# A change to a kernel

A Trainium2 kernel in raw Bass. Each change is traced through the code before it is run; then its result is given, and at the end why.

## The inputs

From the reference program:

~~~python
kernel_name = 'mk_gnn_ffn_d2_gnn_r8_45d8c4'
~~~

The reference program's inputs, by name, type and shape:

~~~text
x: float32 [6250, 256]
src: int32 [100000]
dst: int32 [100000]
edge_type_8: int32 [100000]
L0_gnn_W: float32 [8, 256, 256]
L0_gnn_attn_src: float32 [8, 32]
L0_gnn_attn_dst: float32 [8, 32]
L0_ffn_router_w: float32 [32, 256]
L0_ffn_router_b: float32 [32]
L0_ffn_W1: float32 [32, 256, 64]
L0_ffn_b1: float32 [32, 64]
L0_ffn_W2: float32 [32, 64, 256]
L0_ffn_b2: float32 [32, 256]
L1_gnn_weight: float32 [256, 256]
L1_gnn_attn_l: float32 [4, 64]
L1_gnn_attn_r: float32 [4, 64]
L1_ffn_Wr: float32 [256, 8]
L1_ffn_br: float32 [8]
L1_ffn_ln_g: float32 [8, 256]
L1_ffn_ln_b: float32 [8, 256]
L1_ffn_W1: float32 [8, 256, 1024]
L1_ffn_b1: float32 [8, 1024]
L1_ffn_W2: float32 [8, 1024, 256]
L1_ffn_b2: float32 [8, 256]
~~~

## The kernel

This version passes the check below. Parts that the changes do not touch are left out, as marked.

~~~python
import concourse.bass as bass
from concourse import mybir
from contextlib import ExitStack
F32 = mybir.dt.float32
I32 = mybir.dt.int32
F16 = mybir.dt.float16
BF16 = mybir.dt.bfloat16
ALU = mybir.AluOpType
ACT = mybir.ActivationFunctionType
AX = mybir.AxisListType
P = 128
N = 6250
D = 256
DC = D // P
# ... lines 15 to 20 left out
E0, F0 = 32, 64
# ... lines 22 to 48 left out
        self.eng, self.sem, self.n = eng, sem, 0
# ... lines 50 to 55 left out
        self.sem, self.ahead = stage.sem(name), ahead
# ... lines 57 to 62 left out
class Landed:
    def __init__(self, stage, name, slots, dmas=1):
        self.sems, self.step = [stage.sem(f"{name}{u}") for u in range(slots)], 16 * dmas
    def start(self, eng):
        for sem in self.sems:
            eng.sem_inc(sem, self.step)
    def slot(self, eng, i, u):
        eng.wait_ge(self.sems[u], (i + 1) * self.step)
    def all(self, eng, n):
        for u, sem in enumerate(self.sems):
            eng.wait_ge(sem, ((n - u + len(self.sems) - 1) // len(self.sems) + 1) * self.step)
# ... lines 74 to 83 left out
    def sb(self, name, shape, dt=F32, side="left"):
        return self.ctx.enter_context(self.nc.sbuf_tensor(f"{self.name}_{name}", shape, dt, side=side))
    def banks(self, n=8):
        return [self.ctx.enter_context(self.nc.psum_tensor(f"{self.name}_bank{i}", [P, 512], F32)) for i in range(n)]
    def sem(self, name):
        self.sems.append(self.nc.alloc_semaphore(f"{self.name}_{name}"))
        return self.sems[-1]
    def block(self):
        return self.ctx.enter_context(self.nc.Block())
def col(ap, start, size=1):
    out = ap[:, start:start + size] if isinstance(start, int) else ap[:, bass.ds(start, size)]
    if size == 1 and len(ap.shape) > 2:
        names = " ".join("abcd"[: len(ap.shape) - 2])
        out = out.rearrange(f"p o {names} -> p (o {names})")
    return out
# ... lines 99 to 123 left out
class Norm:
# ... lines 125 to 134 left out
    def tile_stats(self, v, ch, t0, t1):
        with v.Fori(0, (t1 - t0) // 6) as i:
            for u in range(6):
                self.nc.vector.bn_stats(col(self.k.stats, i * 6 + t0 + u), col(self.k.x, i * 6 + t0 + u)).then_inc(self.dve, 1)
        for t in range(t1 - (t1 - t0) % 6, t1):
            self.nc.vector.bn_stats(col(self.k.stats, t), col(self.k.x, t)).then_inc(self.dve, 1)
# ... lines 141 to 155 left out
    def normalise(self, v, t, u):
        self.t_ps.slot(v, t)
        self.nc.vector.tensor_scalar(self.xn[:, u, :], col(self.k.x, t), col(self.mean, t), col(self.rstd, t),
# ... lines 159 to 200 left out
def relation_rows(nc, a, k):
    with Stage(nc, "rows") as s:
# ... lines 203 to 213 left out
        NP = len(pieces)
# ... lines 215 to 233 left out
        seen, mask = s.sb("node_rows", [P, MC0, GE]), s.sb("masks", [P, MC0, 3, MW])
        fst, lst, prv = (s.sb(n, [WIN0, WK]) for n in ("first_of", "last_of", "before_of"))
        one, link, nxt = (s.sb(n, [WIN0, WK]) for n in ("one", "link", "next"))
# ... lines 237 to 254 left out
        h_ps, h_ok = Count(s, "h_in_psum", NP), Count(s, "h_kept", NP)
# ... lines 256 to 261 left out
        stored = Landed(s, "h_rows_stored", 2)
# ... lines 263 to 316 left out
        def _(sp):
# ... lines 318 to 324 left out
            with nc.allow_non_contiguous_dma(reason="the first edge of each run of 128, attention vectors"):
# ... lines 326 to 341 left out
                for t in range(NT):
                    sp.wait_ge(h_ok.sem, NP * t + NP + NP)
# ... lines 344 to 373 left out
        def _(act):
# ... lines 375 to 381 left out
            h_ok.start(act)
            for r in range(R):
# ... lines 384 to 387 left out
                nc.scalar.activation(to, got_w, ACT.Copy, scale=WS).then_inc(wt_hi, 1)
            def keep(t):
# ... lines 390 to 392 left out
                nc.scalar.activation(xh[0][:, t % 2, :], bank[t % 2][:, 0:D], ACT.Copy, scale=XS).then_inc(x_hi, 1)
            keep(0)
            act.wait_ge(v_ps, 1)
            for i in range(4):
                to, got_v = v_turned(0, i)
                nc.scalar.activation(to, got_v, ACT.Copy, scale=WS).then_inc(v_hi, 1)
            for t in range(NT):
# ... lines 400 to 405 left out
                for q, (o0, o1) in enumerate(pieces):
                    h_ps.done(act, t * NP + q)
                    o1 = min(o1, HW)
                    last = nc.scalar.activation(line_[:, o0:o1], bank[2 + q][:, 0:o1 - o0], ACT.Copy, scale=1.0 / (XS * WS))
                    if q == NP - 1:
                        last = nc.scalar.activation(k.dst_half[0][:, t, :], bank[2 + q][:, o1 - o0:o1 - o0 + R * H0], ACT.Copy, scale=DS / (XS * WS))
                    last.then_inc(h_ok.sem, 1)
        @block.vector
        def _(v):
# ... lines 415 to 417 left out
            ch.link(nc.vector.tensor_copy(k.col[:, :], col_i[:, :]))
            ch.link(nc.vector.tensor_copy(k.iota[:, :], lane[:, 0:P]))
            ch.link(nc.vector.memset(k.ones[:, :], 1.0))
            ch.link(nc.vector.tensor_scalar(k.ident[:, :], k.iota[:, :], k.col[:, 0:1], None, ALU.is_equal))
            ch.link(nc.vector.tensor_scalar(k.before[:, :], k.iota[:, :], k.col[:, 0:1], None, ALU.is_gt))
# ... lines 423 to 440 left out
            def positions():
                for j in range(2):
                    ch.link(nc.vector.tensor_scalar(lim[:, j:j + 1], k.col[0:NT, :], float(P), float(P * j), ALU.mult, ALU.add))
# ... lines 444 to 468 left out
            def groups():
                for c in range(GC):
                    ch.link(nc.vector.tensor_scalar(grp[:, c:c + 1], k.col[:, :], float(c * P), None, ALU.add))
# ... lines 472 to 493 left out
            def w_low(r):
                v.wait_ge(wt_hi, r + 1)
                to, got_w = w_turned(1, r)
                nc.vector.scalar_tensor_tensor(to, got_w, WS, w_turned(0, r)[0], ALU.mult, ALU.subtract).then_inc(wt_free, 1)
            def v_low(i):
                v.wait_ge(v_hi, 4)
                to, got_v = v_turned(1, i)
                nc.vector.scalar_tensor_tensor(to, got_v, WS, v_turned(0, i)[0], ALU.mult, ALU.subtract).then_inc(v_ok, 1)
            def x_low(t):
                v.wait_ge(x_hi, t + 1)
                nc.vector.scalar_tensor_tensor(xh[1][:, t % 2, :], bank[t % 2][:, 0:D], XS, xh[0][:, t % 2, :], ALU.mult, ALU.subtract).then_inc(norm.t_ok.sem, 1)
            def half_low(t):
                v.wait_ge(h_ok.sem, NP * t + NP + NP)
                o = HW - pieces[-1][0]
                nc.vector.scalar_tensor_tensor(k.dst_half[1][:, t, :], bank[6][:, o:o + R * H0], DS / (XS * WS), k.dst_half[0][:, t, :],
# ... lines 509 to 586 left out
        def _(pe):
# ... lines 588 to 612 left out
            def product(t, u):
                norm.t_ok.done(pe, t)
                for q, (o0, o1) in enumerate(pieces):
                    h_ok.slot(pe, t * NP + q)
# ... lines 617 to 647 left out
def attend0(nc, a, k):
    with Stage(nc, "sum") as s:
# ... lines 650 to 662 left out
        S = H0 * K18 + 2
# ... lines 664 to 721 left out
        def _(act):
            act.wait_ge(minus_ok, 2)
            def turn(n):
# ... lines 725 to 728 left out
                nc.scalar.activation(far[:, :], near[:, p, :], ACT.Abs, bias=minus[:, 0:1]).then_inc(far_ok, 1)
# ... lines 730 to 732 left out
                nc.scalar.activation(flat(hotT[:, p, :, :]), far[:, :], ACT.Relu, scale=-1.0 / DS, bias=unit[:, 0:1]).then_inc(turned, 1)
            def one_hot(m):
                if m:
                    act.wait_ge(hot_ok, m)
                for u in range(ST):
                    last = nc.scalar.activation(off[:, u * P:(u + 1) * P], k.iota[:, :], ACT.Abs, bias=k.minus_local[:, m * ST + u:m * ST + u + 1])
# ... lines 739 to 742 left out
                nc.scalar.activation(flat(hot[:, m % 3, :, :]), off[:, :], ACT.Relu, scale=-1.0, bias=k.ones[:, 0:1]).then_inc(hot_ok, 1)
# ... lines 744 to 768 left out
        def _(v):
            nc.vector.tensor_scalar(minus[:, :], k.col[:, :], -1.0, None, ALU.mult).then_inc(minus_ok, 1)
# ... lines 771 to 803 left out
            def add(g, b):
# ... lines 805 to 807 left out
                nc.vector.tensor_tensor(col(k.acc, b), sum_b[g % SG][:, 0:W0], col(k.acc, b), ALU.add).then_inc(added, 1)
# ... lines 809 to 854 left out
            def rescale(w, b):
# ... lines 856 to 860 left out
                to = col(k.acc, b)
# ... lines 862 to 908 left out
        def _(pe):
            def pick(n):
# ... lines 911 to 914 left out
                for u in range(ST):
                    for j, part_ in enumerate(k.dst_half):
                        last = nc.tensor.matmul(pick_b[n % 2][:, u * R * H0:(u + 1) * R * H0], hotT[:, n % 2, u, :], col(part_, b[u // G]), start=(j == 0), stop=(j == 1))
# ... lines 918 to 986 left out
class Route:
# ... lines 988 to 999 left out
        self.at = s.sb("at", [P, NT])
# ... lines 1001 to 1021 left out
        logits, work, at = self.logits[:, t0:t1, :], self.work[:, t0:t1, :], self.at[:, t0:t1]
# ... lines 1023 to 1033 left out
    def vector(self, v, ch):
        nc, K = self.nc, self.K
        v.wait_ge(self.iotas, 1)
        ch.link(nc.vector.tensor_scalar(self.valid[:, :], self.k.col[:, :], float(TAIL), None, ALU.is_lt))
# ... lines 1038 to 1091 left out
        self.lane_share = s.sb("lane_share", [P, n])
        self.hot_ok, self.hot_full, self.hot_used = s.sem("slots_marked"), s.sem("slots_ready"), s.sem("slots_used")
        self.steps = [range(q, min(q + 4, n)) for q in range(0, n, 4)]
    def codes(self, v, ch):
        nc = self.nc
        ch.link(nc.vector.tensor_scalar(self.valid[:, :], self.k.col[:, :], float(TAIL), None, ALU.is_lt))
        ch.link(nc.vector.tensor_copy(self.iota16[:, :], self.k.iota[:, :]))
        share = self.lane_share[:, :]
        ch.link(nc.vector.tensor_scalar(share, self.k.iota[:, 0:self.top * NT], 1.0, None, ALU.add))
        ch.link(nc.vector.reciprocal(share, share))
        ch.link(nc.vector.tensor_scalar(share, share, self.k.col[:, 0:1], None, ALU.mult))
    def slots(self, v, ch):
        nc = self.nc
        for j in range(self.top):
            ch.link(nc.vector.tensor_copy(self.place_i[:, j * NT:(j + 1) * NT], self.place[j][:, :]))
        ch.link(nc.vector.tensor_scalar(self.place_i[:, :], self.place_i[:, :], 7, None, ALU.arith_shift_right))
        ch.link(nc.vector.tensor_copy(self.first[:, :], self.place_i[:, :]))
        for j in range(self.top):
            part = slice(j * NT, (j + 1) * NT)
            ch.link(nc.vector.scalar_tensor_tensor(self.lane[:, part], self.first[:, part], float(-P), self.place[j][:, :], ALU.mult, ALU.add))
        for j in range(self.top):
            part = self.first[:, (j + 1) * NT - 1:(j + 1) * NT]
            ch.link(nc.vector.tensor_scalar(part, part, 1.0, self.valid[:, 0:1], ALU.add, ALU.mult))
            ch.link(nc.vector.tensor_scalar(part, part, -1.0, None, ALU.add))
        T = self.slot_tiles
        for b, step in enumerate(self.steps):
            if b >= 2:
                v.wait_ge(self.hot_used, b - 1)
            for q in step:
                i = q - step[0]
                nc.vector.tensor_scalar(self.hot_lane[:, b % 2, i, :], self.iota16[:, :], self.lane[:, q:q + 1], None, ALU.is_equal)
                last = nc.vector.tensor_scalar(self.hot_tile[:, b % 2, i, 0:T], self.iota16[:, 0:T], self.first[:, q:q + 1], float(q + 1), ALU.is_equal, ALU.mult)
            last.then_inc(self.hot_ok, 1)
        v.wait_ge(self.hot_used, len(self.steps))
        ch.link(nc.vector.tensor_copy(self.low[:, :], self.bank[0][:, T:2 * T]))
    def slot_lanes(self, act):
        T = self.slot_tiles
        for b, step in enumerate(self.steps):
            act.wait_ge(self.hot_ok, b + 1)
            for q in step:
                i = q - step[0]
                last = self.nc.scalar.activation(self.hot_tile[:, b % 2, i, T:2 * T], self.hot_tile[:, b % 2, i, 0:T], ACT.Copy, scale=self.lane_share[:, q:q + 1])
            last.then_inc(self.hot_full, 1)
    def slot_codes(self, out):
        T = self.slot_tiles
        return self.nc.vector.scalar_tensor_tensor(out, self.bank[0][:, 0:T], float(P), self.low[:, :], ALU.mult, ALU.add)
    def slot_rows(self, pe):
        n = self.top * NT
        for b, step in enumerate(self.steps):
            pe.wait_ge(self.hot_full, b + 1)
            for q in step:
                last = self.nc.tensor.matmul(self.bank[0][:, 0:2 * self.slot_tiles], self.hot_lane[:, b % 2, q - step[0], :], self.hot_tile[:, b % 2, q - step[0], :],
                                             start=(q == 0), stop=(q == n - 1))
            last.then_inc(self.hot_used, 1)
def moe0(nc, a, k):
    with Stage(nc, "moe0") as s:
        bank = s.banks()
        CH, AHEAD, XN = 7, 4, 8
        EQ = 4
        W1Q = E0 // EQ
        PIECES0 = DC * W1Q
        CHUNKS = NT // CH
        assert NT % CH == 0 and AHEAD * CH <= E0
        mean, rstd, var, sd, tmp = (s.sb(n, [P, NT]) for n in ("mean", "rstd", "var", "sd", "tmp"))
        route = Route(nc, s, k, E0, 1)
        w1_in, w1 = s.sb("w1_rows", [P, DC, E0, F0]), [s.sb(f"w1_{n}", [P, DC, E0, F0], F16) for n in ("high", "low")]
        route.work_in(s, bank, flat(w1_in[:, :, :, :]))
        T = route.tiles
        tile_rows = s.sb("slot_rows", [P, T + 4], I32)
        hot = [flat(r[:, :, :])[:, 0:w].bitcast(BF16).rearrange("p (b m l) -> p b m l", b=2, m=4) for r, w in ((route.total, 4 * P), (route.running, 8 * (T + 4)))]
        route.slots_in(s, T + 4, *hot)
        rows_ok = s.sem("slot_rows_ready")
        den = flat(route.work[:, :, :])[:, 0:NT * H0].rearrange("p (t h) -> p t h", h=H0)
        space = s.sb("tiles", [P, 12, D])
        y, xi = (space[:, j * 4:(j + 1) * 4, :] for j in range(2))
        xT = [space[:, 8 + 2 * j:10 + 2 * j, :].rearrange("p u f -> p (u f)").bitcast(F16).rearrange("p (u f) -> p u f", u=4) for j in range(2)]
        spare = flat(route.pick[0][:, :, :])[:, 0:4 * D].rearrange("p (u f) -> p u f", u=4)
        taken = lambda u: (xi if u < 4 else spare)[:, u % 4, :]
        assert T % 8 == 0
        xn, xnT = space[:, 0:XN, :], space[:, XN:XN + 2, :]
# ... lines 1172 to 1181 stand in the diff
        xn_ok, t_ps, t_ok, lg_ps, lg_ok = (s.sem(n) for n in ("xn_ready", "xnT_in_psum", "xnT_ready", "logits_in_psum", "logits_ready"))
# ... lines 1183 to 1189 stand in the diff
        block = s.block()
        def all_written(eng):
            for u in range(XN):
                eng.wait_ge(written[u], 16 * ((NT - u + XN - 1) // XN))
# ... lines 1194 to 1199 stand in the diff
                    pool.wait_ge(x_in[n % AHEAD], 16 * (n // AHEAD + 1) if n < CHUNKS - 1 else 16 * (n // AHEAD + 2))
                pool.wait_ge(mean_ok, t + 1)
                nc.gpsimd.tensor_tensor(k.x[:, t, :], k.x[:, t, :], x[:, n % AHEAD, u, :], ALU.add).then_inc(node_ok, 1)
            all_written(pool)
            pool.wait_ge(rows_ok, 1)
            for n in range(T + 4):
                x_ps.slot(pool, n)
                nc.gpsimd.indirect_dma_start(taken(n % 8), None, k.xn0, bass.IndirectOffsetOnAxis(tile_rows[:, n:n + 1], 0)).then_inc(tile_in[n % 8], 16)
        @block.sync
        def _(sp):
            def load_x(n):
                t0, t1 = n * CH, (n + 1) * CH
                if t1 < NT:
                    sp.dma_start(x[:, n % AHEAD, :, :], a["x"][t0 * P:t1 * P, :].rearrange("(t p) f -> p t f", p=P)).then_inc(x_in[n % AHEAD], 16)
                else:
                    sp.dma_start(x[:, n % AHEAD, 0:CH - 1, :], a["x"][t0 * P:(t1 - 1) * P, :].rearrange("(t p) f -> p t f", p=P)).then_inc(x_in[n % AHEAD], 16)
                    sp.dma_start(x[0:TAIL, n % AHEAD, CH - 1, :], a["x"][(NT - 1) * P:N, :]).then_inc(x_in[n % AHEAD], 16)
            for n in range(AHEAD):
                load_x(n)
            out_ok.start(sp)
            for c in range(CHUNKS):
                if c + AHEAD < CHUNKS:
# ... lines 1222 to 1228 stand in the diff
            sp.wait_ge(node_ok, NT)
            v = a["L0_ffn_b2"].rearrange("e h -> (e h)").rearrange("(o n) -> o n", o=1)
            sp.dma_start(flat(b2[:, :, :]), v.broadcast_to([P, v.shape[1]])).then_inc(loaded_b, 16)
            def save(i, u):
                y_ok.done(sp, i * 4 + u)
                sp.dma_start(rows(k.ys0, (i * 4 + u) * P, P), y[:, u, :]).then_inc(out_ok.sems[u], 16)
            turns(sp, T, 4, save)
            out_ok.all(sp, T)
        @block.scalar
        def _(act):
            act.dma_start(rw_n[:, :], a["L0_ffn_router_w"]).then_inc(router, 16)
            act.dma_start(rb[:, :], a["L0_ffn_router_b"].rearrange("(o e) -> o e", o=1).broadcast_to([P, E0])).then_inc(router, 16)
            act.dma_start(b1_n[:, :], a["L0_ffn_b1"]).then_inc(router, 16)
            def load_piece(i):
                c, e0 = i % DC, i // DC * EQ
                act.dma_start(w1_in[:, c, e0:e0 + EQ, :], a["L0_ffn_W1"][e0:e0 + EQ, c * P:(c + 1) * P, :].rearrange("e p h -> p e h")).then_inc(loaded, 16)
            for c in range(CHUNKS):
                part = slice(c * CH, (c + 1) * CH)
                act.wait_ge(var_ok, c + 1)
                nc.scalar.activation(sd[:, part], var[:, part], ACT.Sqrt).then_inc(sd_ok, 1)
                for t in range(c * CH, (c + 1) * CH):
                    if t >= CH and t % 2 and (t - CH) // 2 < PIECES0:
                        load_piece((t - CH) // 2)
                    if t >= NT - 4:
                        q, h = divmod(t - NT + 4, 2)
                        act.wait_ge(loaded, PIECES0 * 16)
                        nc.scalar.activation(w1[0][:, q, h * E0 // 2:(h + 1) * E0 // 2, :], w1_in[:, q, h * E0 // 2:(h + 1) * E0 // 2, :], ACT.Copy, scale=WS).then_inc(w1_hi, 1)
                    act.wait_ge(t_ps, t + 1)
                    if t >= 2:
                        act.wait_ge(lg_ps, t - 1)
                    nc.scalar.activation(xnT[:, t % 2, :], bank[t % 2][:, 0:D], ACT.Copy).then_inc(t_ok, 1)
            route.slot_lanes(act)
            act.wait_ge(route_ok, 1)
            for n in (x_hi, h_ok, y_ok):
                n.start(act)
            def columns(t, u):
                x_ps.done(act, t)
                nc.scalar.activation(xT[0][:, u, :], x_bank(u)[:, 0:D], ACT.Copy, scale=XS).then_inc(x_hi.sem, 1)
            for u in range(4):
                columns(u, u)
            with act.Fori(0, T // 4) as i:
# ... lines 1270 to 1276 stand in the diff
                    y_add.done(act, i * 4 + u)
                    nc.scalar.activation(y[:, u, :], y[:, u, :], ACT.Relu).then_inc(y_ok.sem, 1)
        @block.vector
        def _(v):
            ch = Chain(v, dve)
            ch.link(nc.vector.tensor_scalar(den, k.acc[:, :, D:W0], 1e-12, None, ALU.add))
            ch.link(nc.vector.reciprocal(den, den))
            def finish(t):
                if t < NT:
                    m = k.x[:, t, :].rearrange("p (h d) -> p h d", h=H0)
                    nc.vector.tensor_tensor(m, m, den[:, t, :].rearrange("p (h o) -> p h o", o=1).broadcast_to([P, H0, HD0]), ALU.mult).then_inc(mean_ok, 1)
            def stats(t):
                v.wait_ge(node_ok, t + 1)
                nc.vector.bn_stats(k.stats[:, t, :], k.x[:, t, :]).then_inc(stat_ok, 1)
            def variance(c):
                part = slice(c * CH, (c + 1) * CH)
                v.wait_ge(stat_ok, (c + 1) * CH)
                moments(nc, ch, *(k.stats[:, part, i] for i in (1, 2, 4, 5)), mean[:, part], var[:, part], tmp[:, part])
                v.sem_inc(var_ok, 1)
            def scales(c):
                part = slice(c * CH, (c + 1) * CH)
                v.wait_ge(sd_ok, c + 1)
                rsqrt_newton(nc, ch, rstd[:, part], tmp[:, part], var[:, part], sd[:, part])
            def normalise(t):
                if t >= XN:
                    v.wait_ge(t_ps, t - XN + 1)
                    v.wait_ge(written[t % XN], 16 * (t // XN))
                nc.vector.tensor_scalar(xn[:, t % XN, :], k.x[:, t, :], mean[:, t:t + 1], rstd[:, t:t + 1], ALU.subtract, ALU.mult).then_inc(xn_ok, 1)
            def logits(c):
                v.wait_ge(lg_ps, (c + 1) * CH)
                nc.vector.tensor_tensor(route.logits[:, c * CH:(c + 1) * CH, :], bank[2 + c % 2][:, 0:CH * E0].rearrange("p (t e) -> p t e", t=CH),
                                        rb[:, :].rearrange("p (o e) -> p o e", o=1).broadcast_to([P, CH, E0]), ALU.add).then_inc(lg_ok, 1)
            LEAD = 3
            for t in range(LEAD):
                finish(t)
            for t in range(CH):
                finish(t + LEAD)
                stats(t)
            variance(0)
            v.wait_ge(router, 48)
            v.wait_ge(rw_ps, 1)
            nc.vector.tensor_copy(b1[:, :], bank[4][0:F0, DC * E0:(DC + 1) * E0]).then_inc(rw_ok, 1)
            nc.vector.tensor_copy(rw[:, :, :], bank[4][:, 0:DC * E0].rearrange("p (c e) -> p c e", c=DC)).then_inc(rw_ok, 1)
            for c in range(CHUNKS):
                more = c + 1 < CHUNKS
                t0, t1 = c * CH, (c + 1) * CH
                if more:
                    finish(t1 + LEAD)
                    stats(t1)
                scales(c)
                for j in range(CH):
                    normalise(t0 + j)
                    if more and j + 1 < CH:
                        finish(t1 + j + 1 + LEAD)
                        stats(t1 + j + 1)
                    if j == 2 and c:
                        logits(c - 1)
                if more:
                    variance(c + 1)
            route.codes(v, ch)
            v.wait_ge(w1_hi, 4)
            nc.vector.scalar_tensor_tensor(flat(w1[1][:, :, :, :]), flat(w1_in[:, :, :, :]), WS, flat(w1[0][:, :, :, :]), ALU.mult, ALU.subtract).then_inc(w1_ok, 1)
            v.wait_ge(w1_ok, 1)
            logits(CHUNKS - 1)
            v.wait_ge(lg_ok, CHUNKS)
            route.choose(v, ch)
            route.vector(v, ch)
            route.slots(v, ch)
            route.slot_codes(tile_rows[:, :]).then_inc(rows_ok, 1)
            route.tile_experts(v, ch)
            ch.link(nc.vector.tensor_copy(k.rows0[:, :], route.place[0][:, :]))
            v.sem_inc(route_ok, 1)
            for n in (x_ok, y_add):
                n.start(v)
            v.wait_ge(loaded_b, 2 * 16)
            all_written(v)
            def column_rest(t, u):
                x_hi.done(v, t)
                nc.vector.scalar_tensor_tensor(xT[1][:, u, :], x_bank(u)[:, 0:D], XS, xT[0][:, u, :], ALU.mult, ALU.subtract).then_inc(x_ok.sem, 1)
            for u in range(4):
                column_rest(u, u)
            with v.Fori(0, T // 4) as i:
                e = registers(nc, mybir.EngineType.DVE, route.expert[0:1, bass.ds(i * 4, 4)], E0 - 1)
                for u in range(4):
                    column_rest(i * 4 + 4 + u, u)
                for u in range(4):
                    y_ps.done(v, i * 4 + u)
                    out_ok.slot(v, i, u)
                    nc.vector.tensor_tensor(y[:, u, :], y_bank(u)[:, 0:D], col(b2, e[u]), ALU.add).then_inc(y_add.sem, 1)
        @block.tensor
        def _(pe):
            pe.wait_ge(router, 48)
            nc.tensor.transpose(bank[4][0:F0, DC * E0:(DC + 1) * E0], b1_n[:, :], k.ident[0:E0, 0:E0])
            for c in range(DC):
                last = nc.tensor.transpose(bank[4][:, c * E0:(c + 1) * E0], rw_n[:, c * P:(c + 1) * P], k.ident[0:E0, 0:E0])
            last.then_inc(rw_ps, 1)
            pe.wait_ge(rw_ok, 2)
            def rows_turned(t):
                pe.wait_ge(xn_ok, t + 1)
                if t >= 2:
                    pe.wait_ge(t_ok, t - 1)
                for c in range(DC):
                    last = nc.tensor.transpose(bank[t % 2][:, c * P:(c + 1) * P], xn[:, t % XN, c * P:(c + 1) * P], k.ident[:, :])
                last.then_inc(t_ps, 1)
            def product(t):
                n, j = divmod(t, CH)
                pe.wait_ge(t_ok, t + 1)
                if j == 0 and n >= 2:
                    pe.wait_ge(lg_ok, n - 1)
                for c in range(DC):
                    last = nc.tensor.matmul(bank[2 + n % 2][:, j * E0:(j + 1) * E0], xnT[:, t % 2, c * P:(c + 1) * P], rw[:, c, :], start=(c == 0), stop=(c == DC - 1))
                last.then_inc(lg_ps, 1)
            for c in range(CHUNKS):
                rows_turned(c * CH)
                for t in range(c * CH, (c + 1) * CH):
                    if t + 1 < (c + 1) * CH:
                        rows_turned(t + 1)
                    product(t)
            route.tensor(pe)
            route.slot_rows(pe)
# ... lines 1397 to 1402 stand in the diff
            def turn(i, slot):
                u = slot % 4
                pe.wait_ge(tile_in[slot], (i + 1) * 16)
                for c in range(DC):
                    last = nc.tensor.transpose(x_bank(u)[:, c * P:(c + 1) * P], taken(slot)[:, c * P:(c + 1) * P], k.ident[:, :])
                last.then_inc(x_ps.sem, 1)
            def four(n, i, half):
                e = registers(nc, mybir.EngineType.PE, route.expert[0:1, bass.ds(n, 4)], E0 - 1)
                for u in range(4):
                    x_ok.done(pe, n + u)
                    h_ok.slot(pe, n + u + 2)
                    for part, (pw, px) in enumerate(passes):
                        for c in range(DC):
                            last = nc.tensor.matmul(h_bank(u)[0:F0, 0:P], col(w1[pw][:, c], e[u]), xT[px][:, u, c * P:(c + 1) * P],
                                                    start=(part == 0 and c == 0), stop=(part == 2 and c == DC - 1))
                    last.then_inc(h_ps.sem, 1)
                for u in range(4):
                    turn(i + half, 4 * (1 - half) + u)
                for u in range(4):
                    h_ok.done(pe, n + u)
                    y_add.slot(pe, n + u + 2)
                    nc.tensor.matmul(y_bank(u)[:, 0:D], hT[:, u, :], col(w2, e[u]), start=True, stop=True).then_inc(y_ps.sem, 1)
            for u in range(4):
                turn(0, u)
            with pe.Fori(0, T // 8) as i:
                for half in range(2):
                    four(i * 8 + half * 4, i, half)
class Weights:
    def __init__(self, nc, s, a):
        self.nc, self.a = nc, a
        self.early = s.sb("early", [P, EARLY, 2048], F32, "right")
        self.stage = s.sb("stage", [P, 3, 2048], F32, "right")
        self.staged = [s.sem(f"staged{u}") for u in range(EARLY + 3)]
        self.high_ok, self.low_ok = s.sem("high_ready"), s.sem("low_ready")
    def rest(self, s):
        self.w1 = [s.sb(f"w1_{n}", [P, DC, E1 * F1], F16) for n in ("high", "low")]
        self.w2 = [s.sb(f"w2_{n}", [P, E1, MC * D], F16) for n in ("high", "low")]
    def first(self, e):
        return 2 * e - 1 if e else 0
    def second(self, e):
        return min(2 * e + 2, PIECES - 1)
    def place(self, n):
        return (self.early[:, n, :], n, 1) if n < EARLY else (self.stage[:, (n - EARLY) % 3, :], EARLY + (n - EARLY) % 3, (n - EARLY) // 3 + 1)
    def part(self, n):
        staged = self.place(n)[0]
        if n == 0 or n % 2 and n < PIECES - 1:
            e = (n + 1) // 2
            return (lambda: [t[:, :, e * F1:(e + 1) * F1] for t in self.w1]), staged.rearrange("p (c h) -> p c h", c=DC), self.a["L1_ffn_W1"][e].rearrange("(c p) h -> p c h", p=P)
        e = n // 2 - 1 if n < PIECES - 1 else E1 - 1
        return ((lambda: [t[:, e, :].rearrange("p (m d) -> p m d", m=MC) for t in self.w2]), staged.rearrange("p (m d) -> p m d", m=MC),
                self.a["L1_ffn_W2"][e].rearrange("(m p) d -> p m d", p=P))
    def load(self, sp, n):
        if n >= EARLY + 3:
            sp.wait_ge(self.low_ok, n - 2)
        _, to, src = self.part(n)
        sp.dma_start(to, src).then_inc(self.staged[self.place(n)[1]], 16)
    def high(self, act, n):
        to, src, _ = self.part(n)
        _, sem, turn = self.place(n)
        act.wait_ge(self.staged[sem], 16 * turn)
        self.nc.scalar.activation(to()[0], src, ACT.Copy, scale=WS).then_inc(self.high_ok, 1)
    def low(self, v, n):
        to, src, _ = self.part(n)
        v.wait_ge(self.high_ok, n + 1)
        high, low = to()
        self.nc.vector.scalar_tensor_tensor(low, src, WS, high, ALU.mult, ALU.subtract).then_inc(self.low_ok, 1)
PIECES, EARLY = 2 * E1, 2
def attend1(nc, a, k):
    with Stage(nc, "gnn1") as s:
        bank = s.banks()
        CH, SLOTS, SETS = 7, 8, 4
        CHUNKS, GROUPS = NT // CH, NT // 4
        mean, rstd, var, sd, tmp = (s.sb(n, [P, NT]) for n in ("mean", "rstd", "var", "sd", "tmp"))
        y = s.sb("expert_rows", [P, SLOTS, D])
        xn, xT = s.sb("xn", [P, 2, D]), s.sb("xnT", [P, 2, D])
        W = D + 2 * H1
        w, wT = s.sb("w", [P, DC, W]), s.sb("wT", [P, DC, D])
        ablk = s.sb("attn_blocks", [P, DC, 2 * H1])
        g = s.sb("rows_out", [P, SLOTS, W])
        got, left = s.sb("gathered", [P, SETS, 4, W]), s.sb("row_half", [P, SETS, 4, H1])
        prod = y[:, 0:4, :].rearrange("p u (h d) -> p u h d", h=H1)
        two = y[:, 4:6, :].rearrange("p a (u h d) -> p (a u) h d", u=2, h=2)
# ... lines 1485 to 1573 left out
        def _(act):
# ... lines 1575 to 1603 left out
            def row(t):
# ... lines 1605 to 1607 left out
                nc.scalar.activation(out1[:, t % RING2, 0:D], xn1[:, t % RING2, :], ACT.Identity, scale=rstd2[:, (c + 1) % 2, 1, i:i + 1], bias=off2[:, t:t + 1]).then_inc(row_ok, 1)
# ... lines 1609 to 1858 left out
MC = F1 // P
XS, WS, HS, DS = 64.0, 256.0, 64.0, 64.0
def experts1(nc, a, k):
    with Stage(nc, "moe1") as s:
# ... lines 1863 to 1866 left out
        w1, w2 = k.weights.w1, k.weights.w2
        lg, lb, b1 = s.sb("gain_T", [P, DC, E1]), s.sb("shift_T", [P, DC, E1]), s.sb("b1_T", [P, E1, MC])
# ... lines 1869 to 1922 left out
        def _(act):
# ... lines 1924 to 1928 left out
            def scale(t, u):
                node_ok.done(act, t)
                y_ok.done(act, t)
                for h in range(2):
                    last = nc.scalar.activation(y[:, u, h, :], y[:, u, h, :], ACT.Copy, scale=share[:, u, h:h + 1])
                last.then_inc(scaled.sem, 1)
            def turn(t, u, e):
                x_ps.done(act, t)
                xs_ok.slot(act, t)
                for c in range(DC):
                    last = nc.scalar.activation(xe[:, u, c, :], bank[4 + u][:, c * B1:(c + 1) * B1], ACT.Identity,
                                                scale=col(lg[:, c, :], e), bias=col(lb[:, c, :], e))
                last.then_inc(xe_ok.sem, 1)
            def gelu(t, u, e):
                for q in range(Q):
                    h_ps.done(act, Q * t + q)
                    hs_ok.slot(act, Q * t + q)
                    for m in range(2):
                        last = nc.scalar.activation(hg[:, q, m * B1:(m + 1) * B1], bank[q][:, m * B1:(m + 1) * B1], ACT.Gelu,
                                                    scale=1.0 / (XS * WS), bias=col(b1[:, :, 2 * q + m], e))
# ... lines 1949 to 1954 left out
            def pair(i, early):
                e = registers(nc, SC, route.expert[0:1, i * 2:i * 2 + 4] if early else route.expert[0:1, bass.ds(i * 2, 4)], E1 - 1)
                for u in range(2):
# ... lines 1958 to 1961 left out
                    if u:
                        scale(i * 2, 0)
                    gelu(i * 2 + 1 + u, 1 - u, e[1 + u])
                scale(i * 2 + 1, 1)
# ... lines 1966 to 1970 left out
        def _(v):
# ... lines 1972 to 1974 left out
            for j, t in ((0, lg), (1, lb)):
                nc.vector.tensor_scalar(t[:, :, :], bank[7][:, j * DC * E1:(j + 1) * DC * E1].rearrange("p (c e) -> p c e", c=DC), XS, None, ALU.mult)
            nc.vector.tensor_copy(b1[:, :, :], bank[7][:, 4 * E1:4 * E1 + E1 * MC].rearrange("p (e m) -> p e m", e=E1)).then_inc(small_ok, 1)
            k.weights.low(v, 0)
            def target(t, u):
# ... lines 1980 to 1982 left out
                for j, mine in enumerate((k.slot_first, k.slot_second)):
                    last = nc.vector.tensor_tensor(either[:, u, j, :], tags[:, u, :, j], col(mine, t * 2, 2), ALU.mult)
# ... lines 1985 to 2007 left out
            def result(i, u, e):
                y_ps.done(v, i * 2 + u)
                nc.vector.scalar_tensor_tensor(y[:, u], bank[6 + u][:, :].rearrange("p (h f) -> p h f", h=2), 1.0 / (HS * WS),
                                               col(b2, e).rearrange("p (o f) -> p o f", o=1).broadcast_to([P, 2, D]), ALU.mult, ALU.add).then_inc(y_ok.sem, 1)
# ... lines 2012 to 2032 left out
        def _(pe):
# ... lines 2034 to 2061 left out
            def down(t, u, e):
                y_ok.slot(pe, t)
                hs_ok.done(pe, Q * t + Q - 1)
                for h in range(2):
                    for m in range(MC):
                        for n, (pw, ph) in enumerate(passes):
                            last = nc.tensor.matmul(bank[6 + u][:, h * D:(h + 1) * D], hh[ph][:, u, m, h * P:(h + 1) * P], col(w2[pw], e)[:, m * D:(m + 1) * D],
# ... lines 2069 to 2091 left out
def build(nc, a):
# ... lines 2093 to 2103 left out
    k.ys0 = nc.dram_tensor("results0", [route_tiles(E0, 1) * P, D], F32).ap()
# ... lines 2105 to 2107 left out
    with Stage(nc, "all") as s:
        k.iota, k.ident, k.before, k.ones = (s.sb(n, [P, P]) for n in ("iota", "ident", "before", "ones"))
        k.col = s.sb("col", [P, 1])
# ... lines 2111 to 2131 left out
_INS = ["x", "src", "dst", "edge_type_8", "L0_gnn_W", "L0_gnn_attn_src", "L0_gnn_attn_dst", "L0_ffn_router_w",
        "L0_ffn_router_b", "L0_ffn_W1", "L0_ffn_b1", "L0_ffn_W2", "L0_ffn_b2", "L1_gnn_weight", "L1_gnn_attn_l",
# ... lines 2134 to 2150 left out
~~~

## The check

Each version is built for the chip and then run in the instruction-level simulator with its race detector on. The run must end, and the outputs must be finite and agree with the reference within bounds. A version can fail by a data race, a semaphore race, a deadlock, NaN or inf, wrong values, a read of memory that it has not written, or a refusal by the build. The simulator fills memory that was never written with NaN and refuses most reads of bytes that still belong to an earlier tile.

## Change 1, to the kernel above

~~~diff
--- before.py
+++ after.py
@@ -1172,10 +1172,10 @@
         rw_n, rw = s.sb("router_natural", [E0, D]), s.sb("router", [P, DC, E0])
         rb = s.sb("router_bias", [P, E0])
         x_bank, h_bank, y_bank = (lambda u: bank[u]), (lambda u: bank[4 + u % 2]), (lambda u: bank[6 + u % 2])
-        w2 = s.sb("w2", [F0, E0, D])
+        w2 = s.sb("w2", [P, E0, D])
         b1_n, b1, b2 = s.sb("b1_rows", [E0, F0]), s.sb("b1_T", [F0, E0]), s.sb("b2", [P, E0, D])
         x = b2[:, 0:AHEAD * CH, :].rearrange("p (n t) f -> p n t f", n=AHEAD)
-        hT = s.sb("hidden_T", [F0, 4, P])
+        hT = s.sb("hidden_T", [P, 4, P])
         router, loaded, loaded_b, rw_ps, rw_ok = (s.sem(n) for n in ("router_loaded", "weights_loaded", "biases_loaded", "router_in_psum", "router_ready"))
         x_in = [s.sem(f"x_loaded{u}") for u in range(AHEAD)]
         dve, mean_ok, node_ok, stat_ok, var_ok, sd_ok = (s.sem(n) for n in ("dve", "mean_ready", "x_ready", "stats_ready", "var_ready", "sd_ready"))
@@ -1183,7 +1183,7 @@
         written = [s.sem(f"xn_written{u}") for u in range(XN)]
         route_ok, w1_hi, w1_ok = s.sem("route_ready"), s.sem("w1_high"), s.sem("w1_split")
         tile_in = [s.sem(f"tile_loaded{u}") for u in range(8)]
-        out_ok = Landed(s, "y_written", 4)
+        out_ok, below_ok = Landed(s, "y_written", 4), s.sem("zeros_below")
         x_ps = Count(s, "x_in_psum", 8)
         x_hi, x_ok, h_ps, h_ok, y_ps, y_add, y_ok = (Count(s, n, 4) for n in (
             "xT_high", "xT_split", "hidden_T_in_psum", "hidden_T_ready", "y_in_psum", "y_biased", "y_ready"))
@@ -1194,6 +1194,8 @@
         @block.gpsimd
         def _(pool):
             route.pool()
+            nc.gpsimd.memset(hT[F0:P, :, :], 0.0).then_inc(below_ok, 1)
+            nc.gpsimd.memset(w2[F0:P, :, :], 0.0).then_inc(below_ok, 1)
             for t in range(NT):
                 n, u = divmod(t, CH)
                 if u == 0:
@@ -1222,7 +1224,7 @@
                     sp.wait_ge(node_ok, (c + 1) * CH)
                     load_x(c + AHEAD)
                 if c == 2:
-                    sp.dma_start(w2[:, :, :], a["L0_ffn_W2"].rearrange("e h d -> h e d")).then_inc(loaded_b, 16)
+                    sp.dma_start(w2[0:F0, :, :], a["L0_ffn_W2"].rearrange("e h d -> h e d")).then_inc(loaded_b, 16)
                 for t in range(c * CH, (c + 1) * CH):
                     sp.wait_ge(xn_ok, t + 1)
                     sp.dma_start(k.xn0[(t + 1) * P:(t + 2) * P, :], xn[:, t % XN, :]).then_inc(written[t % XN], 16)
@@ -1270,7 +1272,7 @@
                 e = registers(nc, mybir.EngineType.Activation, route.expert[0:1, bass.ds(i * 4, 4)], E0 - 1)
                 for u in range(4):
                     h_ps.done(act, i * 4 + u)
-                    nc.scalar.activation(hT[:, u, :], h_bank(u)[0:F0, 0:P], ACT.Relu, bias=col(b1, e[u]), scale=1.0 / (XS * WS)).then_inc(h_ok.sem, 1)
+                    nc.scalar.activation(hT[0:F0, u, :], h_bank(u)[0:F0, 0:P], ACT.Relu, bias=col(b1, e[u]), scale=1.0 / (XS * WS)).then_inc(h_ok.sem, 1)
                 for u in range(4):
                     columns(i * 4 + 4 + u, u)
                 for u in range(4):
@@ -1397,6 +1399,7 @@
             pe.wait_ge(route_ok, 1)
             pe.wait_ge(w1_ok, 1)
             pe.wait_ge(loaded_b, 2 * 16)
+            pe.wait_ge(below_ok, 2)
             passes = ((0, 0), (0, 1), (1, 0))
             for n in (x_ps, h_ps, y_ps):
                 n.start(pe)
~~~

### Trace

1. The hunks, in order.
- `w2` grows from `[F0, E0, D]` = [64, 32, 256] to `[P, E0, D]` = [128, 32, 256], fp32.
- `hT` grows from [64, 4, 128] to [128, 4, 128], fp32.
- A new semaphore `below_ok` ("zeros_below") is allocated.
- GpSimd gains two memsets after `route.pool()`: `hT[64:128]` and `w2[64:128]`, each adding 1 to `below_ok`.
- The SP load of W2 now writes `w2[0:F0, :, :]`, still adding 16 to `loaded_b`.
- The ScalarE Relu now writes `hT[0:F0, u, :]`; source, bias and `h_ok` are unchanged.
- TensorE gains `pe.wait_ge(below_ok, 2)` after its `loaded_b` wait.
- Outside the diff, the text of `matmul(y_bank(u)[:, 0:D], hT[:, u, :], col(w2, e[u]), ...)` stays, but both operands now span 128 partitions.

2. Does SBUF use grow? Per partition `w2` takes 32 × 256 × 4 = 32768 bytes and `hT` takes 4 × 128 × 4 = 2048 bytes, before and after. A tensor of fewer than 128 partitions already has its bytes reserved on all 128. The footprint is the same, so no sum is needed.

3. Are the memsets legal operands? Both targets come from `s.sb`, so they lie in SBUF, which GpSimd may write; no PSUM operand appears. `memset` is among the common operations in the Trainium skill, "GPSIMD Engine Reference". The range starts at partition 64 and covers 64 partitions, the partitions of Q7 cores 4 to 7. The free sizes are 512 and 8192 fp32 elements, contiguous. `w2[F0:P, :, :]` has steps 256 and 1, far below the 16-bit step bound. Partitions come from dim 0 with a one-row step. Both operands are legal.

4. Do the memsets conflict with their GpSimd neighbours? The instruction before them is inside `route.pool()`, whose body is left out. It is a method of `route`, called with no arguments, and `hT` and `w2` are locals of `moe0` that no printed call hands to `route`: `work_in` gets `bank` and `w1_in`, `slots_in` gets views of `route.total` and `route.running`. The two memsets write different tensors and read nothing, so the lack of order between Q7 cores across consecutive instructions has nothing to corrupt. The following instructions are the adds on `k.x` and `x`, where `x = b2[:, 0:AHEAD * CH, :]`. That is a view of `b2`, not of `w2`. The neighbours share no bytes with the memsets.

5. Do the new bytes still belong to another user? Partitions 64 to 127 of both tensors were reserved but unnamed before. The printed aliases of this stage are views of `space`, `b2`, `w1_in`, `route.work`, `route.pick[0]`, `route.total` and `route.running`; none covers `w2` or `hT`. The stage entry and exit code is left out. The memsets sit inside the same `block` as the W2 load and the Relu, which write the lower halves of the same two tensors, so they fall within the lifetime that `s.sb` gives these tensors.

6. Does the W2 load race with the memset of `w2`? SP issues the load at `c == 2` after `sp.wait_ge(node_ok, 21)` (2 + 4 < 7), and the memset itself carries `below_ok`. The load writes partitions 0 to 63 and the memset writes partitions 64 to 127. The byte sets are disjoint, so order is not required. The source `e h d -> h e d` has shape [64, 32, 256], equal to `w2[0:F0, :, :]`, and the row pitch is unchanged. `loaded_b` still gets 16 from this load and 16 from the `b2` load, and both waiters ask for the full 32.

7. Does the Relu race with the memset of `hT`? The Relu writes `hT[0:64, u, :]` from `h_bank(u)[0:64, 0:128]` with bias `col(b1, e[u])` of shape [64, 1]; all three have 64 partitions from partition 0. The memset writes partitions 64 to 127 only. They are ordered as well: the Relu follows `h_ps.done(act, i * 4 + u)`, and `h_ps` is raised by matmuls in `four`, which TensorE issues only after `pe.wait_ge(below_ok, 2)`.

8. The semaphore `below_ok`. It has two increments of 1, each attached to its memset, and one wait for 2. The values run 0, 1, 2. Only both completions reach 2, whichever memset finishes first, so the wait cannot be met by different sets of increments. It is allocated through `s.sem`, which appends it to `self.sems` with the rest of the stage. One more semaphore is small against the 256 on the core, of which some are reserved; the full count cannot be formed from the printed lines.

9. Can the new wait deadlock? The memsets depend only on `route.pool()` finishing. In the passing version the GpSimd adds that raise `node_ok` follow `route.pool()`, and TensorE's first `xn_ok` wait depends on `node_ok` through `stats` and `normalise`. So `route.pool()` finishes long before TensorE reaches `route_ok`, and the memsets, which hold no wait, come before those adds. `below_ok` reaches 2 without anything from TensorE's later stream.

10. The widened matmul, by hand. `hT[:, u, :]` is [128, 128] as the stationary operand. `col(w2, e[u])` slices `[:, ds(e, 1)]` and folds to [128, 256]. The contraction is 128 on both sides from partition 0, and the output `y_bank(u)[:, 0:256]` is 128 × 256 fp32, 1 KiB of one bank.
- First trip, n = 0, u = 0: `h_ok.done(pe, 0)` covers rows 0 to 63 of `hT[:, 0, :]`; `below_ok` ≥ 2 covers rows 64 to 127 of both; `loaded_b` ≥ 32 covers rows 0 to 63 of `w2`; output in bank 6.
- n = 4, u = 1: `h_ok.done(pe, 5)`, slot 1, bank 7; the upper rows are still zero, since the memsets are their only writers.
- Last trip, n = T − 4, u = 3: `h_ok.done(pe, T − 1)`, slot 3, bank 7; `e[u]` ≤ 31 stays inside the 32 experts that the memset covered.

Every byte read is written under its own name before the read.

11. Values and PSUM. Rows 64 to 127 add 0 × 0 = 0 to each sum. Both sides are zeroed, so no 0 × NaN term arises, and the result equals the earlier 64-row sum. `start=True, stop=True` and the 128 output partitions are unchanged, so the written-bits behave as before. The Trainium skill, "PSUM — Partial Sum Buffer", warns about TensorE writes from different row tiles into one bank. Banks 6 and 7 now receive full-height matmuls from row 0, and the neighbouring transposes and `h` matmuls write banks 0 to 5. No waits were removed.

12. Weighing. No fault certain on any schedule was found. The riskiest new access is the matmul's read of partitions 64 to 127 of `hT` and `w2`, and `pe.wait_ge(below_ok, 2)` closes it after both memsets complete. The load and the memset on `w2` touch disjoint partitions. The remaining uncertainty lies in the left-out stage code. The version is expected to build, finish and match the reference.

Verdict before the run: it passes the check (chance of passing: 93 in 100).

### Result

The version failed with a data race.

~~~text
RaceCondition: Serialization hazard (Pool instruction with Q7 core 0 writing SBUF partitions 64-79 then Pool instruction with Q7 core 4 writing SBUF partitions 64-79): the earlier instruction is Pool instruction #985 and engine Pool is only synchronized with Pool instructions through #982 when the current instruction issues; two Q7 cores both reading, or both writing, the same 16 SBUF partitions at the same time can corrupt data and hang the Pool engine (seen on trn2 hardware). Make the Pool engine wait for the earlier instruction's completion before it issues the current one.
Earlier instruction:
I-27915 :  PL Memset out=[dt.float32@moe0_w2_set+524288:[[8192, 64], [1, 8192]]] mode=Const constant=0  update:S[moe0_zeros_below]++1
Current instruction:
I-27918 :  PL TensorTensor wait:S[moe0_mean_ready]>=1 out=[dt.float32@nodes_acc_set:[[12936, 128], [1, 256]]] in=[dt.float32@nodes_acc_set:[[12936, 128], [1, 256]], dt.float32@moe0_b2_set:[[8192, 128], [1, 256]]] op=AluOpType.add  update:S[moe0_x_ready]++1
~~~

## Trying a fix

The message pairs the new `memset` of `w2[F0:P, :, :]`, Pool instruction #985, with the first add into `k.x`. Q7 cores are counted from an operand's start partition, so core 0 writes partitions 64-79 in the memset. The add starts at partition 0 and gives those partitions to core 4. Pool is synchronized only through #982; the add's wait on `mean_ready` does not cover #985. Step 3's cores 4 to 7 are wrong, and step 4 compared bytes only. The `hT` memset has the same slip. A repair must remove the shifted split or wait out each memset. Memsets from partition 0 match the following full-height adds, and likely whatever `route.pool()` issues. Zeroing lower `w2` rows then requires the SP load to follow the memset of `w2`, which an SP wait for `below_ok` states outright.

~~~diff
--- before.py
+++ after.py
@@ -1195,6 +1195,6 @@
         def _(pool):
             route.pool()
-            nc.gpsimd.memset(hT[F0:P, :, :], 0.0).then_inc(below_ok, 1)
-            nc.gpsimd.memset(w2[F0:P, :, :], 0.0).then_inc(below_ok, 1)
+            nc.gpsimd.memset(hT[:, :, :], 0.0).then_inc(below_ok, 1)
+            nc.gpsimd.memset(w2[:, :, :], 0.0).then_inc(below_ok, 1)
             for t in range(NT):
                 n, u = divmod(t, CH)
@@ -1225,4 +1225,5 @@
                     load_x(c + AHEAD)
                 if c == 2:
+                    sp.wait_ge(below_ok, 2)
                     sp.dma_start(w2[0:F0, :, :], a["L0_ffn_W2"].rearrange("e h d -> h e d")).then_inc(loaded_b, 16)
                 for t in range(c * CH, (c + 1) * CH):
~~~

Both memsets now assign partitions 64-79 to core 4, as the adds do. The new risk is overlap in the lower halves: the W2 load now waits for both memsets, and the Relu follows them through `below_ok`, TensorE and `h_ps`. The SP wait adds no cycle, because the memsets need nothing from the load. Counts stay at 2 and space is unchanged. A hidden fault in left-out stage code is the main remaining doubt. Chance of passing: 92 in 100.

The patched version passed the check.

The run confirms that memsets starting at partition 0 end the Pool hazard; the patched version was not run on a chip. The patch cures the fault. It orders the W2 load after both memsets and zeroes rows 0 to 63 of both tensors, which the load and the Relu then overwrite. "A repair must remove the shifted split or wait out each memset" is too narrow: the memsets could also leave GpSimd. The remark on `route.pool()` rests on left-out lines.

## Why change 1 failed

The deciding rule comes from the message: two Q7 cores may not both write, or both read, the same 16 partitions at once, whichever tensors those partitions hold. The Trainium skill, "GPSIMD Engine Reference", adds that consecutive Pool instructions are no barrier between cores. Before the change, no printed GpSimd instruction starting at partition 64 preceded the adds. The message reports corruption and hangs seen on trn2; this kernel was not run on a chip.

The trace in hindsight. Step 4 went wrong in what it concluded: "The neighbours share no bytes with the memsets" is true, but it does not rule the hazard out. Its false sentence is the one that ends "so the lack of order between Q7 cores across consecutive instructions has nothing to corrupt". The step assumed that disjoint tensors end the question, and never asked whether GpSimd waits for the memsets to complete. It does not: the only wait on `below_ok` was TensorE's.

Step 3 prepared the error by counting the Q7 cores from partition 0 of the memory instead of the operand's start. With that mapping, the memset and the add seem to use the same cores on the same partitions.

Step 12 therefore named the wrong riskiest access: the matmul's read was closed, the memset followed by the add was not. Its sentence "The remaining uncertainty lies in the left-out stage code" was false too, because the memset, the add and the waits between them are all printed.

Step 6's conclusion that order is not required holds for the failing version, where the load and the memset write disjoint halves. The patched version makes them overlap and orders them with its new SP wait.

To carry over. When two GpSimd compute instructions start at different partitions, so that different Q7 cores both read or both write the same 16 partitions, check that GpSimd waits, directly or through another engine, for the first one's completion before it issues the second. Starting both at the same partition, or moving one to another engine, also removes the hazard. Different tensors and a wait on another engine alone do not close that check.
